# A change to a kernel

A Trainium2 kernel in Tile. Each change is traced through the code before it is run; then its result is given, and at the end why.

## The inputs

From the reference program:

~~~python
kernel_name = 'mk_decoder_preln_d1_seqx_r2_2b562a'
~~~

The reference program's inputs, by name, type and shape:

~~~text
x: float32 [2, 2048, 512]
ctx_1024: float32 [2, 128, 512]
mask_SxS2_bk0: bool [2048, 128]
L0_attn_w_fc: float32 [512, 512]
L0_attn_w_proj: float32 [512, 512]
L0_attn_ln_g: float32 [512]
L0_attn_ln_b: float32 [512]
L0_xattn_Wq: float32 [512, 1024]
L0_xattn_Wk: float32 [512, 1024]
L0_xattn_Wv: float32 [512, 1024]
L0_xattn_Wo: float32 [1024, 512]
L0_ffn_gate_w: float32 [512, 32]
L0_ffn_shared_gate_w: float32 [512, 1024]
L0_ffn_shared_up_w: float32 [512, 1024]
L0_ffn_shared_down_w: float32 [1024, 512]
L0_ffn_routed_gate_w: float32 [32, 512, 1024]
L0_ffn_routed_up_w: float32 [32, 512, 1024]
L0_ffn_routed_down_w: float32 [32, 1024, 512]
~~~

## The kernel

This version passes the check below. Parts that the changes do not touch are left out, as marked.

~~~python
import concourse.bass as bass
import concourse.tile as tile
from concourse import mybir
from contextlib import ExitStack, contextmanager
from itertools import chain, cycle
from concourse.bass import ds
F32 = mybir.dt.float32
FR = mybir.dt.float32r
BF = mybir.dt.bfloat16
I32 = mybir.dt.int32
U32 = mybir.dt.uint32
U8 = mybir.dt.uint8
A = mybir.AluOpType
AF = mybir.ActivationFunctionType
AX = mybir.AxisListType
EN = mybir.EngineType
PSUM = bass.MemoryType.PSUM
DRAM = bass.MemoryType.DRAM
T = 4096
C = 512
E = 32
FI = 1024
EPS = 1e-5
FLT_MAX = 3.4028234663852886e38
CAP = [448, 384] + [256] * 5 + [192] * 4 + [128] * 13 + [64] * 8
BLOCKS = [-(-c // 128) for c in CAP]
BASE = [sum(BLOCKS[:r]) for r in range(E)]
NB = sum(BLOCKS)
NOV = 64
NBLK = NB + NOV
PAIRS = 3
def f32(ap):
    return ap.bitcast(F32)
class Ctx:
    SLOTS = {"A": 8, "B": 8, "C": 6, "D": 6, "E": 4, "F": 8, "G": 4, "H": 3, "I": 2, "J": 2, "K": 2}
    def __init__(self, tc, stack):
        self.tc, self.nc = tc, tc.nc
        enter = stack.enter_context
        self.c = enter(tc.tile_pool(name="c", bufs=1))
        self.sm = enter(tc.tile_pool(name="sm", bufs=3))
        self.raw = enter(tc.tile_pool(name="raw", bufs=6))
        self.W = enter(tc.tile_pool(name="W", bufs=45))
        self.a = enter(tc.tile_pool(name="a", bufs=1))
        self.ps = enter(tc.tile_pool(name="ps", bufs=2, space=PSUM))
    def tile(self, tag, name, dt=F32, shape=(128, 512)):
        return self.a.tile(list(shape), dt, name=name, tag=tag, bufs=self.SLOTS[tag])
    def piece(self, name, shape=(128, 512)):
        return self.W.tile(list(shape), FR, name=name, tag="W")
    def bank(self, tag, name, shape=(128, 512)):
        return self.ps.tile(list(shape), F32, name=name, tag=tag)
    def small(self, name, n=1, dt=F32, bufs=3):
        return self.sm.tile([128, n], dt, name=name, tag=name, bufs=bufs)
    def after(self, *instructions):
        stack = ExitStack()
        for i in instructions:
            stack.enter_context(self.tc.issue_after(i.ins))
        return stack
@contextmanager
def later(g, n):
    g.tc.cur_priority += n
    yield
    g.tc.cur_priority -= n
def split(g, hi, lo, src, lo_engine=None, hi_engine=None):
    if isinstance(lo_engine, cycle):
        lo_engine = next(lo_engine)
    if hi_engine is None:
        g.nc.scalar.copy(hi, src)
    else:
        hi_engine.tensor_copy(hi, src)
    (lo_engine or g.nc.vector).tensor_tensor(lo, src, f32(hi), A.subtract)
def split_steps(g, dram, hi, lo, lo_engine=None):
    for k in range(len(hi)):
        at = 0
        for h, l in zip(hi[k], lo[k]):
            n = h.shape[-1]
            raw = g.raw.tile([128, n], F32, name="raw", tag="raw")
            g.nc.sync.dma_start(raw[:], dram[k * 128:(k + 1) * 128, at:at + n])
            split(g, h, l, raw[:], lo_engine)
            at += n
        if at > 256 or k % 2:
            yield
def weight_steps(g, dram, nk, width, name, lo_engine=None):
    hi, lo = ([[g.piece(name + z)[:] for _ in range(width // 512)] for _ in range(nk)] for z in "hl")
    yield from split_steps(g, dram, hi, lo, lo_engine)
    return hi, lo
def part(w, k, c):
    return w[k][c // 4][:, c % 4 * 128:c % 4 * 128 + 128]
def run(steps):
    try:
        while True:
            next(steps)
    except StopIteration as end:
        return end.value
def rstd(g, var, n, name):
    nc = g.nc
    ve, r0, t, r = (g.small(name + z, n) for z in ("v", "p", "t", "r"))
    nc.vector.tensor_scalar(ve[:], var, EPS, None, A.add)
    g.pow = nc.gpsimd.tensor_tensor(r0[:], ve[:], g.mhalf[:, 0:n], A.pow)
    nc.vector.scalar_tensor_tensor(t[:], r0[:], -0.5, ve[:], A.mult, A.mult)
    nc.vector.tensor_tensor(t[:], t[:], r0[:], A.mult)
    nc.vector.scalar_tensor_tensor(r[:], t[:], 1.5, r0[:], A.add, A.mult)
    return r
def ln_stats(g, xs, name):
    nc = g.nc
    n = len(xs)
    mv = g.sm.tile([128, n, 2], F32, name=name + "m", tag=name + "m")
    for i, x in enumerate(xs):
        s6 = g.small(name + "s", 6)
        nc.vector.bn_stats(s6[:], x)
        nc.vector.bn_aggr(mv[:, i, :], s6[:])
        yield
    return mv, rstd(g, mv[:, :, 1], n, name)
def normalise(g, out, x, mv, rs, i):
    return g.nc.vector.tensor_scalar(out, x, mv[:, i, 0:1], rs[:, i:i + 1], A.subtract, A.mult)
def three(terms):
    (wh, wl), (xh, xl) = terms
    return (wl, xh), (wh, xl), (wh, xh)
def context_steps(g, ctxT, wk, wv, wq, wo, kst, vst):
    nc = g.nc
    pool = nc.gpsimd
    wk2 = yield from weight_steps(g, wk, 4, 1024, "wk", pool)
    ctx = [[g.piece("ctx", (128, 2, 256)) for _ in range(2)] for _ in range(2)]
    c2 = [[c[k // 2][:, k % 2, :] for k in range(4)] for c in ctx]
    yield from split_steps(g, ctxT, *([[c] for c in cs] for cs in c2), pool)
    ks = [g.piece("ks", (128, 2, 256))[:] for _ in range(2)]
    vs = [g.piece("vs", (128, 2, 128))[:] for _ in range(2)]
    for k in ks:
        nc.gpsimd.memset(f32(k), 0.0)
    yield
    for p in range(8):
# ... lines 131 to 144 left out
    for c in range(2):
        v = yield from weight_steps(g, wv[:, c * 512:(c + 1) * 512], 4, 512, "wv", pool)
        for b in range(2):
            o = g.bank("P4", "cv")
# ... lines 149 to 159 left out
            yield
    g.wq2 = yield from weight_steps(g, wq, 4, 1024, "wq", pool)
    g.wo2 = yield from weight_steps(g, wo, 8, 512, "wo", pool)
def stage0(g, x, wfcT, wpT, lnT, x1, background):
    nc = g.nc
    NT = T // 512
    LAG = 7
    gb = g.c.tile([128, 2, 4], F32, name="gb")
    with later(g, 20):
        nc.sync.dma_start(gb[:], lnT)
    ys, qs = {}, {}
    def prep(t):
        rows = [slice(t * 512 + s * 128, t * 512 + s * 128 + 128) for s in range(4)]
        xt = [g.tile("G", "xt") for _ in rows]
        for v, r in zip(xt, rows):
            nc.sync.dma_start(v[:], x[r, :])
        yield
        mv = g.sm.tile([128, 4, 2], F32, name="am", tag="am")
        for i, v in enumerate(xt):
            s6 = g.small("as", 6)
            nc.vector.bn_stats(s6[:], v[:])
            nc.vector.bn_aggr(mv[:, i, :], s6[:])
            yield
        ve, r0, tt, rs, of = (g.small("a" + z, 8) for z in "vptro")
        nc.vector.tensor_scalar(ve[:, 0:4], mv[:, :, 1], EPS, None, A.add)
        nc.vector.tensor_scalar(ve[:, 4:8], mv[:, :, 1], 1.0 + EPS, EPS * EPS, A.mult, A.add)
        power = nc.gpsimd.tensor_tensor(r0[:], ve[:], g.mhalf[:], A.pow)
        nc.vector.scalar_tensor_tensor(tt[:], r0[:], -0.5, ve[:], A.mult, A.mult)
        nc.vector.tensor_tensor(tt[:], tt[:], r0[:], A.mult)
        nc.vector.scalar_tensor_tensor(rs[:], tt[:], 1.5, r0[:], A.add, A.mult)
        mean = mv[:, :, 0].unsqueeze(1).to_broadcast([128, 2, 4])
        nc.vector.scalar_tensor_tensor(of[:].rearrange("p (a n) -> p a n", a=2), mean, -1.0,
                                       rs[:].rearrange("p (a n) -> p a n", a=2), A.mult, A.mult)
        if t > 0:
            yield
        ys[t] = []
        for i, v in enumerate(xt):
            y = g.tile("C", "y")
            if t == 0 and i % 2:
                nc.vector.tensor_scalar(y[:], v[:], mv[:, i, 0:1], rs[:, 4 + i:5 + i], A.subtract, A.mult)
            else:
                nc.scalar.activation(y[:], v[:], AF.Identity, bias=of[:, 4 + i:5 + i], scale=rs[:, 4 + i:5 + i])
            ys[t].append(y)
            if i % 2:
                yield
        sc = g.small("bv", 4)
        nc.vector.tensor_scalar(sc[:], rs[:, 0:4], 1.0, None, A.add)
        for i, v in enumerate(xt):
            with g.after(power):
                nc.gpsimd.tensor_scalar(v[:], v[:], sc[:, i:i + 1], of[:, i:i + 1], A.mult, A.add)
            nc.sync.dma_start(x1[rows[i], :], v[:])
            if i % 2:
                yield
    def prep_head(t, h):
        pt = g.bank("P4", "pt")
        for s in range(4):
            nc.tensor.transpose(pt[:, s * 128:(s + 1) * 128], ys[t][s][:, h * 128:(h + 1) * 128], g.ident)
        g.q = nc.scalar.activation(pt[:], pt[:], AF.Identity, bias=gb[:, 1, h:h + 1], scale=gb[:, 0, h:h + 1])
        qh, ql = g.tile("E", "qh", FR), g.tile("F", "ql", FR)
        split(g, qh[:], ql[:], pt[:])
        qs[t, h] = (qh, ql)
    run(prep(0))
    steps = weight_steps(g, wfcT, 4, 512, "kw", cycle((nc.vector, nc.gpsimd)))
    kw = run(steps)
    prep_head(0, 0)
    prep_head(0, 1)
    with g.after(g.q):
        vw = run(weight_steps(g, wpT, 4, 512, "vw"))
    prep_head(0, 2)
    prep_head(0, 3)
    P, oT, cur = {}, {}, {}
    def av(t, h, kt):
        p = P.pop((t, h, kt))
        if kt == 0:
            cur["o"] = g.bank("P3", "o")
        o = cur["o"]
        j, rb = divmod(kt, 4)
        for n, (w, y) in enumerate(three(([part(v, rb, j) for v in vw], p))):
            nc.tensor.matmul(o[:], w, y[:], start=kt == 0 and n == 0, stop=kt == 15 and n == 2)
        if kt < 15:
            return
        oT[h] = g.tile("D", "oT")
        nc.scalar.copy(oT[h][:], o[:])
        if h < 3:
            return
        for s in range(4):
            rows = x1[t * 512 + s * 128:t * 512 + s * 128 + 128, :]
            b = g.tile("IJ"[s % 2] if t < NT - 1 else "G", "b")
# ... lines 248 to 252 left out
            nc.sync.dma_start(rows, b[:])
    steps = [(t, h, kt) for t in range(NT) for h in range(4) for kt in range(16)]
    marks = []
    for i, (t, h, kt) in enumerate(steps):
        if h == 0 and kt == 2 and t + 1 < NT:
            todo = prep(t + 1)
            next(todo)
        if t + 1 < NT and (h > 0 or kt > 6) and kt % 2:
            with g.after(*marks):
                next(todo, None)
        if t > 0 and h > 0 and kt % 8 == 6:
            with g.after(*marks):
                next(background, None)
        if h > 0 and t + 1 < NT and kt == 12:
            prep_head(t + 1, h - 1)
# ... lines 268 to 270 left out
        j, rb = divmod(kt, 4)
        for n, (w, y) in enumerate(three(([part(k, j, rb) for k in kw], qs[t, h]))):
            nc.tensor.matmul(s[:], w, y[:], start=n == 0, stop=n == 2)
        if i >= LAG:
            av(*steps[i - LAG])
        r = g.tile("K", "rl")
        m0 = nc.scalar.activation(r[:], s[:], AF.Relu)
        apart = i % 8 in (1, 3, 5, 6, 7)
        p = g.tile("H", "p") if apart else s
# ... lines 280 to 283 left out
        ph, pl = g.tile("A", "ph", FR), g.tile("B", "pl", FR)
        split(g, ph[:], pl[:], p[:], nc.gpsimd if apart else None, nc.vector if i % 8 == 2 else None)
        P[t, h, kt] = (ph, pl)
    run(background)
    for st in steps[len(steps) - LAG:]:
        av(*st)
def place(t):
    at = t // 4 * 4 + t % 2 * 2 + t % 4 // 2
    return slice(at * 256, at * 256 + 256)
def stage1(g, x1, mask, kst, vst, gate, x2, zT, zF, xs, ef, background):
    nc = g.nc
    NT = T // 256
    yT, Q, PP, PT, V, Z = {}, {}, {}, {}, {}, {}
    def transposed(rows, name, tags="BBEF", banks=("P4", "P4")):
        hi, lo = [], []
        for c in range(2):
            pt = g.bank(banks[c], "tr", (128, 2, 256))
            for k in range(2):
                for s in range(2):
                    nc.tensor.transpose(pt[:, k, s * 128:(s + 1) * 128], rows[s][:, (2 * c + k) * 128:(2 * c + k + 1) * 128], g.ident)
            hi.append(g.tile(tags[c], name + "h", FR, (128, 2, 256)))
            lo.append(g.tile(tags[2 + c], name + "l", FR, (128, 2, 256)))
            split(g, hi[c][:], lo[c][:], pt[:])
        return hi, lo
    def prep(t):
        xt = []
        for s in range(2):
            v = g.raw.tile([128, 512], F32, name="xt", tag="raw")
            nc.sync.dma_start(v[:], x1[t * 256 + s * 128:t * 256 + s * 128 + 128, :])
            xt.append(v)
        mk = g.a.tile([128, 2, 128], U8, name="mk", tag="mk", bufs=2)
        tm = t % 8
        nc.sync.dma_start(mk[:].rearrange("p a n -> p (a n)").bitcast(I32), mask[:, tm * 64:tm * 64 + 64])
        yield
        mv, rs = run(ln_stats(g, [v[:] for v in xt], "a"))
        of = g.small("aof", 2)
        nc.vector.scalar_tensor_tensor(of[:], mv[:, :, 0], -1.0, rs[:], A.mult, A.mult)
        for i, v in enumerate(xt):
            nc.scalar.activation(v[:], v[:], AF.Identity, bias=of[:, i:i + 1], scale=rs[:, i:i + 1])
        m = g.a.tile([128, 2, 128], F32, name="m", tag="m", bufs=2)
        nc.vector.tensor_scalar(m[:], mk[:], 1.0, FLT_MAX, A.subtract, A.mult)
        yield
        yT[t] = (*transposed(xt, "y", banks=("P4", "P4") if t else ("P1", "P2")), m)
    with g.after(*g.marks):
        run(prep(0))
    wq2, wo2 = g.wq2, g.wo2
    kt = [g.piece("kt", (128, 2, 256)) for _ in range(8)]
    vt = [g.piece("vt", (128, 2, 2, 128)) for _ in range(4)]
    gw = g.tile("C", "gw", FR, (128, 4, 2 * E))
    graw = g.raw.tile([128, 4, E], F32, name="graw", tag="raw")
    nc.sync.dma_start(graw[:], gate)
    split(g, gw[:, :, 0:E], gw[:, :, E:2 * E], graw[:])
    def load_k(b, q4):
        for p in (2 * q4, 2 * q4 + 1):
            nc.sync.dma_start(f32(kt[p][:]), kst[b, :, p, :, :])
    def load_v(b, q4):
        nc.sync.dma_start(f32(vt[q4][:]), vst[b, :, 2 * q4:2 * q4 + 2, :, :])
    for q4 in range(4):
        load_k(0, q4)
        load_v(0, q4)
    def queries(t, q4):
        hi, lo, m = yT[t]
        o = g.bank("P2", "q", (128, 2, 256))
        for i in range(2):
            p = 2 * q4 + i
            n = 0
            for k in range(4):
                for w, y in three((wq2, (hi, lo))):
                    nc.tensor.matmul(o[:, i, :], part(w, k, p), y[k // 2][:, k % 2, :], start=n == 0, stop=n == 11)
                    n += 1
        qh, ql = g.tile("J", "qh", FR, (128, 2, 256)), g.tile("K", "ql", FR, (128, 2, 256))
        split(g, qh[:], ql[:], o[:])
        Q[t, q4] = (qh, ql)
    def scores(t, q4):
        q2 = Q.pop((t, q4))
        m = yT[t][2]
        out = []
        for s in range(2):
            o = g.bank("P3", "sc")
            for i in range(2):
                p = 2 * q4 + i
                for n, (kk, q) in enumerate(three(((kt[p][:, 0, :], kt[p][:, 1, :]), q2))):
                    nc.tensor.matmul(o[:, i * 256:(i + 1) * 256], q[:, i, s * 128:(s + 1) * 128], kk, start=n == 0, stop=n == 2)
            e = g.tile("A", "e")
            mn, su, ri = (g.small(z, 4, bufs=6) for z in ("mn", "su", "ri"))
            for h in range(4):
                hs = slice(h * 128, (h + 1) * 128)
                nc.vector.tensor_tensor_reduce(out=e[:, hs], in0=o[:, hs], in1=m[:, s, :], scale=-0.125, scalar=FLT_MAX,
                                               op0=A.add, op1=A.min, accum_out=mn[:, h:h + 1])
            with later(g, 40):
                for h in range(4):
                    hs = slice(h * 128, (h + 1) * 128)
                    nc.scalar.activation(e[:, hs], e[:, hs], AF.Exp, bias=mn[:, h:h + 1], scale=-1.0, accum_out=su[:, h:h + 1])
                nc.vector.reciprocal(ri[:], su[:])
                e4 = e[:].rearrange("p (h n) -> p h n", h=4)
                nc.gpsimd.tensor_tensor(e4, e4, ri[:].unsqueeze(2).to_broadcast([128, 4, 128]), A.mult)
            out.append(e)
        PP[t, q4] = out
    def turn(t, q4):
        e = PP.pop((t, q4))
        PT[t, q4] = []
        for i in range(2):
            pt = g.bank("P4", "pt", (128, 2, 256))
            for h in range(2):
                for s in range(2):
                    hs = slice((2 * i + h) * 128, (2 * i + h + 1) * 128)
                    nc.tensor.transpose(pt[:, h, s * 128:(s + 1) * 128], e[s][:, hs], g.ident)
            p2 = g.tile("HB"[i], "ph", FR, (128, 2, 256)), g.tile("IA"[i], "pl", FR, (128, 2, 256))
            split(g, p2[0][:], p2[1][:], pt[:])
            PT[t, q4].append(p2)
    def values(t, q4, h):
        p2 = PT[t, q4]
        if h == 0:
            V[t, q4] = g.raw.tile([128, 2, 256], F32, name="v", tag="raw")
        v = V[t, q4]
        av = g.bank("P2", "av", (128, 2, 256))
        for i in range(2):
            for n, x_ in enumerate(p2[i][::-1]):
                nc.tensor.matmul(av[:, i, :], vt[q4][:, i, h, :], x_[:, h, :], start=n == 0, stop=n == 1)
        at, other = slice(64 * h, 64 * h + 64), slice(64 - 64 * h, 128 - 64 * h)
        nc.scalar.copy(v[at], av[other])
        nc.vector.tensor_tensor(v[at], av[at], v[at], A.add)
        if h == 0:
            return
        del PT[t, q4]
        vh, vl = g.tile("C", "vh", FR, (128, 2, 256)), g.tile("D", "vl", FR, (128, 2, 256))
        split(g, vh[:], vl[:], v[:], nc.gpsimd)
        V[t, q4] = (vh, vl)
    def outputs(t, q4):
        if q4 == 0:
            Z[t] = [g.bank("P1", "wo") for _ in range(2)]
        v2 = V.pop((t, q4))
        for s in range(2):
            for i in range(2):
                p = 2 * q4 + i
                for n, (w, y) in enumerate(three((wo2, v2))):
                    nc.tensor.matmul(Z[t][s][:], y[:, i, s * 128:(s + 1) * 128], w[p][0], start=p == 0 and n == 0, stop=p == 7 and n == 2)
    def finish(t):
        z = []
        rows = [slice(t * 256 + s * 128, t * 256 + s * 128 + 128) for s in range(2)]
        for s in range(2):
            v = g.tile("G", "xr")
# ... lines 426 to 431 left out
        yield
        mv, rs = run(ln_stats(g, [v[:] for v in z], "b"))
        for i, v in enumerate(z):
            if t >= NT - 2:
                z[i] = g.W.tile([128, 512], F32, name="zn", tag="W")
            normalise(g, z[i][:], v[:], mv, rs, i)
        yield
        z2 = transposed(z, "z", "BBEF" if t < NT - 2 else "JJKK")
# ... lines 440 to 442 left out
        with later(g, 40):
            for c in range(2 if t > 3 else 0):
                v = g.tile("D", "zf", F32, (128, 2, 256))
                nc.gpsimd.tensor_tensor(v[:], f32(z2[0][c][:]), f32(z2[1][c][:]), A.add)
                nc.sync.dma_start(zF[:, 2 * c:2 * c + 2, place(t)], v[:])
        yield
# ... lines 449 to 454 left out
        ls = g.a.tile([2 * E, 256], F32, name="ls", tag="ls", bufs=1)
# ... lines 456 to 460 left out
        l = g.sm.tile([128, 2, E], F32, name="l", tag="l", bufs=2)
        nc.vector.tensor_copy(l[:], lg[:, :, E:2 * E])
        nc.vector.tensor_tensor(l[:], lg[:, :, 0:E], l[:], A.add)
        m8 = g.sm.tile([128, 2, 8], F32, name="m8", tag="m8")
        i8 = g.sm.tile([128, 2, 8], U32, name="i8", tag="i8")
# ... lines 466 to 473 left out
        for s in range(2):
            nc.scalar.activation(z[s][:], z[s][:], AF.Copy, scale=sg[:, s:s + 1])
            nc.sync.dma_start(xs[rows[s], :], z[s][:])
    steps = [(t, q4) for t in range(NT) for q4 in range(4)]
    pre, post = {}, {}
    def at(i):
        return steps[i] if 0 <= i < len(steps) else None
    def go(d, k, make):
        if 0 <= k < NT:
            if k not in d:
                d[k] = make(k)
            next(d[k], None)
    for _ in range(2):
        go(pre, 1, prep)
    queries(0, 0)
    for i in range(4 * NT + 12):
        if at(i):
            scores(*at(i))
            if at(i)[0] == NT // 2 - 1:
                load_k(1, i % 4)
        if at(i - 2):
            turn(*at(i - 2))
        if at(i - 3):
            values(*at(i - 3), 0)
        if at(i + 1):
            queries(*at(i + 1))
        if at(i - 5):
            outputs(*at(i - 5))
        if at(i - 3):
            values(*at(i - 3), 1)
            if at(i - 3)[0] == NT // 2 - 1:
                load_v(1, at(i - 3)[1])
        if i % 4 != 1:
            go(pre, (i + 2) // 4 + 1, prep)
        for after in (7, 8, 8, 9, 10, 11):
            if i >= after and (i - after) % 4 == 0:
                go(post, (i - after) // 4, finish)
        for _ in range({4 * NT - 2: 5, 4 * NT + 2: 3}.get(i, 0)):
            next(background)
    run(background)
def bc(ap, axis, n):
    k = ap.shape[-1]
    return ap.unsqueeze(axis).to_broadcast([128, n, k] if axis == 1 else [128, k, n])
def route(g, ef, tab, tri, lists, ids, plan, idx):
    nc = g.nc
    V = nc.vector
    room = []
    def small(name, dt=F32, n=E):
        if not room or room[-1][1] + n > 512:
            room.append([g.raw.tile([128, 512], F32, name="small", tag="raw"), 0])
        v, at = room[-1]
        room[-1][1] += n
        return v[:, at:at + n].bitcast(dt)
    def big(name, tag="K"):
        return g.tile(tag, "R_" + name, BF, (128, E, E))
    def table(name, a, b, op, c=None, op2=None, tag="K"):
        w = big(name, tag)
        V.tensor_tensor(w[:], a, b, op)
        if c is not None:
            V.tensor_tensor(w[:], w[:], c, op2)
        return w
    def total(out, w):
        V.tensor_reduce(out, w, AX.X, A.add)
    consts = g.a.tile([128, 256], F32, name="consts", tag="m", bufs=2)
# ... lines 538 to 540 left out
    tri32 = g.tile("K", "tri32", F32, (128, 256))
    nc.sync.dma_start(tri32[:], tri)
    trib = g.tile("K", "trib", BF, (128, 256))
    V.tensor_copy(trib[:], tri32[:])
    yield
    oh = table("oh", bc(io, 1, E), bc(ef[:], 2, E), A.is_equal, tag="J")
    run, n = oh, 1
    while n < E:
        to = big("run", "JK"[n in (1, 4, 16)])
        nc.scalar.copy(to[:, 0:n, :], run[:, 0:n, :])
        V.tensor_tensor(to[:, n:E, :], run[:, n:E, :], run[:, 0:E - n, :], A.add)
        run, n = to, 2 * n
        yield
    pos = [g.tile("G", "pos", F32, (128, 16, E)) for _ in range(2)]
    for hf in range(2):
        o = g.bank("P4", "rt", (128, 16, E))
        first = 1 - hf
        for w, x, t in ((0, oh, 0), (128, run, -1)):
            k = first if w else 0
            nc.tensor.matmul(o[:, k:, :].rearrange("p t e -> p (t e)"), trib[:, w:w + 128],
                             x[:, 16 * hf + t + k:16 * hf + 16 + t, :].rearrange("p t e -> p (t e)"),
# ... lines 562 to 564 left out
    o = g.bank("P4", "rt", (128, E))
    nc.tensor.matmul(o[:], trib[:, 128:256], run[:, E - 1, :], start=True, stop=True)
    tot, key, rank = small("tot"), small("key"), small("rank")
    V.tensor_copy(tot[:], o[:])
    yield
    V.tensor_scalar(key[:], tot[:], float(E), None, A.mult)
    V.tensor_tensor(key[:], key[:], io, A.subtract)
    total(rank[:], table("gt", bc(key[:], 1, E), bc(key[:], 2, E), A.is_gt)[:])
    yield
# ... lines 574 to 581 left out
    over, oi, nov = small("over"), small("oi", I32), small("nov", n=1)
    V.tensor_tensor(over[:], tot[:], cap[:], A.subtract)
    V.tensor_scalar(over[:], over[:], 0.0, 127.0, A.max, A.add)
    V.tensor_copy(oi[:], over[:])
# ... lines 586 to 601 left out
    V.tensor_scalar(diff[:], ovs[:], float(NB), None, A.add)
    V.tensor_tensor(diff[:], diff[:], base[:], A.subtract)
    for hf in range(2):
        ts = slice(hf * 16, hf * 16 + 16)
        shape = [128, 16, E]
        capb, diffb, baseb = (v[:].unsqueeze(1).to_broadcast(shape) for v in (cap, diff, base))
        sel = g.tile("K", "sel", F32, (128, 16, E))
        past = g.tile("K", "past", F32, (128, 16, E))
        yield
        V.tensor_tensor(sel[:], pos[hf][:], capb, A.is_ge)
        V.tensor_tensor(past[:], sel[:], capb, A.mult)
        V.tensor_tensor(pos[hf][:], pos[hf][:], past[:], A.subtract)
        yield
        V.tensor_tensor(sel[:], sel[:], diffb, A.mult)
# ... lines 616 to 622 left out
    pi, hi = small("pi", I32), small("hi", I32)
# ... lines 624 to 637 left out
    for t in range(E):
        nc.gpsimd.indirect_dma_start(out=flat[t % 4], out_offset=bass.IndirectOffsetOnAxis(ap=dst[:, t:t + 1], axis=0),
                                     in_=toki[:, t:t + 1], in_offset=None)
        if t % 2:
            yield
    parts = []
    for v in lists:
        parts.append(g.W.tile([128, NBLK], I32, name="list", tag="W"))
# ... lines 646 to 651 left out
def shared_weights(g, wg, wu, wd):
    g.sw = {}
    for name, w in (("g", wg), ("u", wu)):
        g.sw[name] = o = [[], []]
        for k in range(4):
            if k % 2 == 0:
                pair = [g.piece("sw", (128, 2, 256)) for _ in range(2)]
            for z in range(2):
                o[z].append([g.piece("sw")[:], pair[z][:, k % 2, :]])
            yield from split_steps(g, w[k * 128:k * 128 + 128, 0:768], o[0][k:], o[1][k:])
    g.sw["d"] = yield from weight_steps(g, wd[0:768, :], 6, 512, "sd")
PRODUCTS = {1: (0, "A11", "B11"), 2: (0, "A12", "B21"), 3: (2, "S4", "B22"), 4: (1, "A22", "T4"),
            5: (2, "S1", "T1"), 6: (1, "S2", "T2"), 7: (1, "S3", "T3")}
TURN = (1, 6, 5, 7, 2, 4, 3)
INPUTS = {"A11": "EEEE", "S2": "FFFF", "S1": "FFFF", "S3": "AAAA", "A12": "AAAA", "A22": "BBBB", "S4": "BBBB"}
def sums(g, zF, G, out, engine):
# ... lines 668 to 670 left out
    for j in range(2):
        a = {}
        for half in range(2):
            for c in range(2):
                a[half, c] = v = g.W.tile([128, 512], F32, name="zs", tag="W")
# ... lines 676 to 679 left out
        engine.tensor_tensor(s1[:], s1[:], s3[:], A.add)
        engine.tensor_tensor(s3[:], s2[:], s3[:], A.subtract)
        yield
        engine.tensor_tensor(s2[:], s1[:], s2[:], A.subtract)
        engine.tensor_tensor(s4[:], s4[:], s2[:], A.subtract)
        for n, v in zip("1234", (s1, s2, s3, s4)):
            out["S" + n].append(v)
        yield
class Pairs:
    def __init__(self, g, sgu, wS):
        self.g, self.sgu, self.wS, self.engine = g, sgu, wS, g.nc.vector
    def raw(self, p, k):
        v = self.g.raw.tile([128, 512], F32, name="raw", tag="raw")
        self.g.nc.sync.dma_start(v[:], self.sgu[p, k])
        return v
    def put(self, v, p=None, n=None):
        g = self.g
        hi, lo = g.piece("swh"), g.piece("swl")
        split(g, hi[:], lo[:], v[:], self.engine)
        if n is not None:
            for i, x in enumerate((hi, lo)):
                g.nc.sync.dma_start(self.wS[p, n - 1, i], f32(x[:]))
        return hi, lo
    def minus(self, out, x, y):
        self.engine.tensor_tensor(out[:], x[:], y[:], A.subtract)
    def sums(self, p):
        b12, b22 = self.raw(p, 1), self.raw(p, 3)
        t3 = self.g.raw.tile([128, 512], F32, name="raw", tag="raw")
# ... lines 708 to 720 left out
        yield
    def steps(self, p, w):
        for n in TURN:
            b = PRODUCTS[n][2]
            if b[0] == "B":
                w[b] = self.put(self.raw(p, "11 12 21 22".split().index(b[1:])))
            else:
                w[b] = self.g.piece("swh"), self.g.piece("swl")
                for i in range(2):
                    self.g.nc.sync.dma_start(f32(w[b][i][:]), self.wS[p, int(b[1]) - 1, i])
            yield
def down_weights(g, wd, p, w):
    for c in range(2):
        raw = g.raw.tile([128, 512], F32, name="raw", tag="raw")
        g.nc.sync.dma_start(raw[:], wd[(2 * p + c) * 128:(2 * p + c + 1) * 128, :])
        w[c] = g.piece("dwh"), g.piece("dwl")
        split(g, w[c][0][:], w[c][1][:], raw[:], g.nc.gpsimd)
        yield
def z_tiles(g, name):
    tags = iter(INPUTS[name])
    return [[g.tile(next(tags), "z", FR) for _ in range(2)] for _ in range(2)]
def load_z(g, zT, SUM, G, name, engine):
    z = z_tiles(g, name)
    for j in range(2):
        if name[0] == "S":
            split(g, z[j][0][:], z[j][1][:], SUM[name][j][:], engine)
            continue
        at = G * 1024 + (int(name[1]) - 1) * 512
        for i in range(2):
            g.nc.sync.dma_start(f32(z[j][i][:]), zT[i, :, (int(name[2]) - 1) * 2 + j, at:at + 512])
    return z
def shared(g, zT, zF, x2, out, pairs, wd, routing, rest, rest_weights):
    nc = g.nc
    NG = T // 1024
    Z, H, ACC, SUM = {}, {}, {}, {}
    def plain_up(t, c, z):
# ... lines 757 to 765 left out
        s = g.tile("H", "s")
        nc.scalar.activation(s[:], o[0][:], AF.Silu)
        nc.vector.tensor_tensor(o[1][:], o[1][:], s[:], A.mult)
        hh, hl = g.tile("C", "hh", FR), g.tile("D", "hl", FR)
        split(g, hh[:], hl[:], o[1][:])
        H[t, c] = (hh, hl)
    def plain_down(t, s):
        o = g.bank("P1" if t == 0 and s > 1 else "P4", "d")
        for c in range(2 * PAIRS):
            for n, (w, y) in enumerate(three((g.sw["d"], H[t, c]))):
                nc.tensor.matmul(o[:], y[:, s * 128:(s + 1) * 128], w[c][0], start=c == 0 and n == 0, stop=c == 2 * PAIRS - 1 and n == 2)
        b = g.tile("I", "b")
        nc.sync.dma_start(b[:], x2[rows(0, t, s), :])
        nc.vector.tensor_tensor(b[:], o[:], b[:], A.add)
        nc.sync.dma_start(out[rows(0, t, s), :], b[:])
    def rows(G, half, s):
        at = (4 * G + s // 2 * 2 + half) * 256 + s % 2 * 128
        return slice(at, at + 128)
    def up(G, p, w, between):
# ... lines 785 to 788 left out
        def gate_or_up(x, v, s, half, c):
            if x == 0:
                nc.scalar.activation(s[:], v, AF.Silu)
                return
            engine = nc.gpsimd if (half, c) == (1, 1) else nc.vector
            engine.tensor_tensor(v, v, s[:], A.mult)
            hh, hl = g.tile("C", "hh", FR), g.tile("D", "hl", FR)
            split(g, hh[:], hl[:], v, engine)
            H[G, p, half, c] = hh, hl
        for n in TURN:
            at, a, b = PRODUCTS[n]
            for x in range(2):
                o = banks[at][x]
                for j in range(2):
                    wj = [v[:, x * 256 + j * 128:x * 256 + j * 128 + 128] for v in w[b]]
                    for m, (y, z) in enumerate(three((wj, [v[:] for v in Z[a][j]]))):
                        nc.tensor.matmul(o[:], y, z, start=(at, x) not in begun, stop=j == 1 and m == 2, skip_group_check=True)
                        begun.add((at, x))
                if n == 1:
                    P1[x] = g.tile("G", "p1")
                    nc.scalar.copy(P1[x][:], o[:])
                elif n == 6:
                    U2[x] = g.tile("H", "u2")
                    nc.vector.tensor_tensor(U2[x][:], o[:], P1[x][:], A.add)
                elif n == 7:
                    U3[x] = g.tile("I", "u3")
# ... lines 815 to 820 left out
                elif n == 2:
                    if x == 0:
                        new.append(g.tile("H", "s"))
# ... lines 824 to 831 left out
    def down(G, p, w, half, s):
# ... lines 833 to 837 left out
        if p == 0:
            ACC[half, s] = g.W.tile([128, 512], F32, name="acc", tag="W")
# ... lines 840 to 845 left out
    parts = sums(g, zF, 1, SUM, nc.vector)
    ahead = chain(pairs.sums(0), pairs.sums(1), pairs.steps(0, w))
    for t in range(2):
        z = [[g.tile(("EF", "AB")[t][i], f"z{i}", FR) for _ in range(4)] for i in range(2)]
# ... lines 850 to 852 left out
        for c in range(2 * PAIRS):
# ... lines 854 to 856 left out
            plain_up(t, c, z)
            if t == 1 or c > 1:
                next(ahead, None)
                if t == 1 and c < 3:
                    next(ahead, None)
            if t == 1:
                next(parts, None)
    for n in TURN:
        a = PRODUCTS[n][1]
        Z[a] = load_z(g, zT, SUM, 1, a, nc.vector)
        next(ahead, None)
    run(ahead)
    pairs.engine = nc.gpsimd
    steps = [(G, p) for G in range(1, NG) for p in range(PAIRS)]
    before, parts = [lambda s=s: plain_down(1, s) for s in range(4)], None
    for n, (G, p) in enumerate(steps):
        last = n + 1 == len(steps)
        if p == PAIRS - 2 and G + 1 < NG:
            parts = sums(g, zF, G + 1, SUM, nc.gpsimd)
        wn = {}
        ahead = rest_weights if last else pairs.steps(steps[n + 1][1], wn)
        behind = down_weights(g, wd, p, w)
        more = pairs.sums(2) if n == 0 else None
        def between(a):
            next(ahead, None)
            if len(before) < 5:
                next(behind, None)
            if parts:
                next(parts, None)
            if p == PAIRS - 1 and G + 1 < NG:
                Z[a] = load_z(g, zT, SUM, G + 1, a, nc.gpsimd)
            if before:
                before.pop(0)()
            if more:
                next(more, None)
            next(routing, None)
        up(G, p, w, between)
        while before:
            before.pop(0)()
        for _ in ahead:
            pass
        before = [lambda a=(G, p, w, half, s): down(*a) for half in (1, 0) for s in range(4)]
        w = wn
    run(routing)
    rest.load(0)
    while before:
        before.pop(0)()
def rest_weights(g, wg, wu, wd):
    g.rest = {}
    for name, w in (("g", wg), ("u", wu)):
        g.rest[name] = o = [[], []]
        for z in range(2):
            t = [g.piece("rw", (128, 2, 256)) for _ in range(2)]
            o[z] += [[t[k // 2][:, k % 2, :]] for k in range(4)]
        yield from split_steps(g, w[:, 256 * PAIRS:], *o)
    g.rest["d"] = yield from weight_steps(g, wd[256 * PAIRS:, :], 2, 512, "rd")
class Rest:
    def __init__(self, g, zT, out):
        self.g, self.zT, self.out = g, zT, out
        self.Z, self.S, self.H = {}, {}, {}
    def load(self, b):
        g, nc = self.g, self.g.nc
        z = []
        for c in range(2):
            z.append([])
            for i in range(2):
                v = g.tile("E", "z", FR, (128, 2, 256))
                nc.sync.dma_start(f32(v[:]), self.zT[i, :, 2 * c:2 * c + 2, place(b)])
                z[c].append(v)
        self.Z[b] = z
    def product(self, b, which, tag):
        g, nc = self.g, self.g.nc
        p = g.bank(tag, which, (128, 2, 256))
        for i in range(2):
            n = 0
            for k in range(4):
                for w, x in three((g.rest[which], self.Z[b][k // 2])):
                    nc.tensor.matmul(p[:, i, :], part(w, k, i), x[:, k % 2, :], start=n == 0, stop=n == 11)
                    n += 1
        return p
    def gate(self, b):
        g, nc = self.g, self.g.nc
        p = self.product(b, "g", "P2")
        s = g.tile("G", "s", F32, (128, 2, 256))
        nc.scalar.activation(s[:], p[:], AF.Silu)
        self.S[b] = s
    def up(self, b):
        g, nc = self.g, self.g.nc
        p = self.product(b, "u", "P3")
        s = self.S.pop(b)
        nc.vector.tensor_tensor(s[:], p[:], s[:], A.mult)
        hh, hl = g.tile("C", "hh", FR, (128, 2, 256)), g.tile("D", "hl", FR, (128, 2, 256))
        split(g, hh[:], hl[:], s[:])
        self.H[b] = hh, hl
        del self.Z[b]
    def down(self, b):
        g, nc = self.g, self.g.nc
        h = self.H.pop(b)
        for j in range(2):
# ... lines 956 to 961 left out
            v = g.tile("I", "v")
            nc.scalar.copy(v[:], o[:])
            nc.gpsimd.dma_start(self.out[b * 256 + j * 128:b * 256 + j * 128 + 128, :], v[:], accum_op=A.add)
def routed(g, xs, rest, plan, idx, wg, wu, wd, out):
    nc = g.nc
    big = [r for r in range(E) if CAP[r] > 128]
    one = [r for r in range(E) if CAP[r] == 128]
    half = [r for r in range(E) if CAP[r] == 64]
    order = []
    while big or one or half:
        few = half[:1] + one[:1] if half else one[:2]
        order += big[:1] + few
        big, one, half = big[1:], [r for r in one if r not in few], half[1:]
    X, S, HT, W = {}, {}, {}, {}
    turns = {"u": cycle("W"), "d": cycle("A" * 8 + "B" * 8), "raw": cycle("rFrFFrFrFFrFrF")}
    def raw_tile():
        tag = next(turns["raw"])
        return g.raw.tile([128, 512], F32, name="raw", tag="raw") if tag == "r" else g.tile(tag, "raw")
    def piece(name, which):
        tag = next(turns["d" if which == "d" else "u"])
        return g.piece(name)[:] if tag == "W" else g.tile(tag, name, FR)[:]
    def load(r, which):
        if r not in W:
            W[r] = {"e": nc.values_load(plan[0:1, r:r + 1], engines=[EN.SP], min_val=0, max_val=E - 1)}
        src, width = {"g": (wg, 1024), "u": (wu, 1024), "d": (wd, 512)}[which]
        m = src[ds(W[r]["e"], 1), :, :].rearrange("o k d -> (o k) d")
        hi, lo = [None] * 8, [None] * 8
        for n in range(8):
            k = n if width == 512 else 2 * n % 8 + n // 4
            hi[k], lo[k] = piece("rh", which), piece("rl", which)
            raw = raw_tile()
            rows, cols = (k, 0) if width == 512 else (k // 2, k % 2)
            nc.sync.dma_start(raw[:], m[rows * 128:(rows + 1) * 128, cols * 512:(cols + 1) * 512])
            split(g, hi[k], lo[k], raw[:])
        W[r][which] = hi, lo
    def gather(b, r, m):
        X[b] = []
        for j in range(-(-m // 128)):
            x = g.tile("H", "x")
            rows = slice(0, min(m, 128))
            nc.gpsimd.indirect_dma_start(out=x[rows], out_offset=None, in_=xs,
                                         in_offset=bass.IndirectOffsetOnAxis(ap=idx[rows, b + j:b + j + 1], axis=0))
            X[b].append(x)
    def turned(x, m, bank, tags):
        for k in range(4):
            nc.tensor.transpose(bank[:, k * m:(k + 1) * m], x[0:m, k * 128:(k + 1) * 128], g.ident[0:m, 0:m])
        hi = g.tile(tags[0], "th", FR, (128, 4, 128))
        if m == 64:
            split(g, hi[:, :, 0:64], hi[:, :, 64:128], bank[:, 0:256].rearrange("p (k n) -> p k n", k=4))
            return (hi,)
        lo = g.tile(tags[1], "tl", FR, (128, 4, 128))
        split(g, hi[:], lo[:], bank[:].rearrange("p (k n) -> p k n", k=4))
        return hi, lo
    def turn(b, r, m, tag="P1"):
        x = X.pop(b)
        if m < 256:
            X[b] = turned(x[0], m, g.bank(tag, "pt"), "JK")
            return
        X[b] = []
        for c in range(2):
            pt = g.bank("P4", "pt", (128, 2, 256))
            for k in range(2):
                for j in range(2):
                    nc.tensor.transpose(pt[:, k, j * 128:(j + 1) * 128], x[j][:, (2 * c + k) * 128:(2 * c + k + 1) * 128], g.ident)
            hi, lo = g.tile("J", "th", FR, (128, 2, 256)), g.tile("K", "tl", FR, (128, 2, 256))
            split(g, hi[:], lo[:], pt[:])
            X[b].append((hi, lo))
    def product(p, x, w):
        n, last = 0, len(x) * (1 + len(x[0][0])) - 1
        for (xk, k), wk in zip(x, w):
            terms = three((wk, xk)) if len(xk) == 2 else [(v, xk[0]) for v in wk[::-1]]
            for v, y in terms:
                nc.tensor.matmul(p[:], y[:, k, :], v, start=n == 0, stop=n == last)
                n += 1
    def up_product(b, r, which, tag):
        hi, lo = W[r][which]
        for n in range(2):
            p = g.bank(tag, which)
            product(p, [(X[b], k) for k in range(4)], [(hi[2 * k + n], lo[2 * k + n]) for k in range(4)])
            yield p
    def both(out, p, n=0):
        at, other = slice(64 * n, 64 * n + 64), slice(64 - 64 * n, 128 - 64 * n)
        nc.scalar.copy(out[at], p[other])
        nc.vector.tensor_tensor(out[at], p[at], out[at], A.add)
    def gate(b, r, m):
        S[b] = []
        for n, p in enumerate(up_product(b, r, "g", "P2")):
            if m == 64:
                if n == 0:
                    S[b].append(g.tile("G", "s"))
                both(S[b][0], p, n)
            else:
                s = g.tile("G", "s")
# ... lines 1055 to 1058 left out
    def up(b, r, m):
        if m == 64:
            u = g.tile("D", "u")
            for n, p in enumerate(up_product(b, r, "u", "P3")):
                both(u, p, n)
            s = S[b][0]
            nc.vector.tensor_tensor(s[:], u[:], s[:], A.mult)
            return
        for s, p in zip(S[b], up_product(b, r, "u", "P3")):
            nc.vector.tensor_tensor(s[:], p[:], s[:], A.mult)
    def hidden(b, r, part):
        if part == 0:
            HT[b] = []
        for q in (2 * part, 2 * part + 1):
            o = []
            for which, tag in (("g", "P2"), ("u", "P3")):
                p = g.bank(tag, which, (128, 2, 256))
                for i in range(2):
                    cols = slice((2 * q + i) % 4 * 128, (2 * q + i) % 4 * 128 + 128)
                    n = 0
                    for k in range(4):
                        piece = 2 * k + q // 2
                        for w, x in three((W[r][which], X[b][k // 2])):
                            nc.tensor.matmul(p[:, i, :], w[piece][:, cols], x[:, k % 2, :], start=n == 0, stop=n == 11)
                            n += 1
                o.append(p)
            s = g.tile("G", "s", F32, (128, 2, 256))
            nc.scalar.activation(s[:], o[0][:], AF.Silu)
            nc.vector.tensor_tensor(s[:], o[1][:], s[:], A.mult)
            hh, hl = g.tile("C", "hh", FR, (128, 2, 256)), g.tile("D", "hl", FR, (128, 2, 256))
            split(g, hh[:], hl[:], s[:])
            HT[b].append((hh, hl))
    def turn_h(b, r, m):
        if m == 64:
# ... lines 1093 to 1097 left out
            for n in range(2):
                h = g.tile("C", "th", FR, (128, 4, 128))
# ... lines 1100 to 1103 left out
    def down(b, r, m):
        h = HT.pop(b)
        hi, lo = W[r]["d"]
        for j in range(-(-m // 128)):
# ... lines 1108 to 1116 left out
            v = g.tile("I", "v")
# ... lines 1118 to 1121 left out
            rows = slice(0, min(m, 128))
            nc.gpsimd.indirect_dma_start(out=out, out_offset=bass.IndirectOffsetOnAxis(ap=idx[rows, b + j:b + j + 1], axis=0),
                                         in_=v[rows], in_offset=None, bounds_check=T - 1, oob_is_err=False, compute_op=A.add)
    left = [(b, None, 256) for b in range(T // 256)]
    blocks = [left.pop(0)]
    for r in order:
        at = 0
        while at < CAP[r]:
            m = next(m for m in (256, 128, 64) if at + m <= CAP[r])
            blocks.append((BASE[r] + at // 128, r, m))
            at += m
        if CAP[r] != 128 and left:
            blocks.append(left.pop(0))
    blocks += left
    nxt = dict(zip(order, order[1:]))
    def prepare(b, r, m):
        if r is None:
            if b > 0:
                rest.load(b)
        else:
            gather(b, r, m)
    def first(b, r, m):
        if r is None:
            rest.gate(b)
        elif m < 256:
            gate(b, r, m)
        else:
            hidden(b, r, 0)
    def second(b, r, m):
        if r is None:
            rest.up(b)
        elif m < 256:
            up(b, r, m)
        else:
            hidden(b, r, 1)
    def third(b, r, m):
        if r is None:
            rest.down(b)
        else:
            down(b, r, m)
    def turn_x(b, r, m, *tag):
        if r is not None:
            turn(b, r, m, *tag)
    def turn_hidden(b, r, m):
        if r is not None:
            turn_h(b, r, m)
    with later(g, -200):
        prepare(*blocks[0])
        prepare(*blocks[1])
        turn_x(*blocks[0], "P3")
    for w in "gud":
        load(order[0], w)
    for i, block in enumerate(blocks):
        b, r, m = block
        last = r is not None and (i + 1 == len(blocks) or blocks[i + 1][1] != r)
        if i + 2 < len(blocks):
            prepare(*blocks[i + 2])
# ... lines 1179 to 1195 left out
def overflow(g, xs, plan, ids, wg, wu, wd, out):
    nc, tc = g.nc, g.tc
    with tc.tile_pool(name="a4", bufs=1) as a, tc.tile_pool(name="ps4", bufs=1, space=PSUM) as ps:
        n = nc.values_load(plan[0:1, 96:97], min_val=0, max_val=NOV)
        with tc.For_i(0, n, 1) as i:
            e = nc.values_load(plan[0:1, ds(i + 32, 1)], engines=[EN.SP], min_val=0, max_val=E - 1)
            ix = a.tile([128, 1], I32, name="ix")
            nc.sync.dma_start(ix[:], ids[:, ds(i + NB, 1)])
            w = []
            for src, nk, width in ((wg, 4, 1024), (wu, 4, 1024), (wd, 8, 512)):
                v = a.tile([128, nk, width], F32, name=f"w{len(w)}")
                nc.sync.dma_start(v[:], src[ds(e, 1), :, :].rearrange("o (k p) d -> p (o k) d", p=128))
                w.append(v)
            x = a.tile([128, C], F32, name="x")
            nc.gpsimd.indirect_dma_start(out=x[:], out_offset=None, in_=xs,
                                         in_offset=bass.IndirectOffsetOnAxis(ap=ix[:, 0:1], axis=0))
            pt = ps.tile([128, 512], F32, name="pt")
            for k in range(4):
                nc.tensor.transpose(pt[:, k * 128:(k + 1) * 128], x[:, k * 128:(k + 1) * 128], g.ident)
            xT = a.tile([128, 512], F32, name="xT")
            nc.vector.tensor_copy(xT[:], pt[:])
            h = a.tile([128, 2, 512], F32, name="h")
            for c in range(2):
                o = []
                for j in range(2):
                    p = ps.tile([128, 512], F32, name=f"p{j}{c}")
# ... lines 1222 to 1226 left out
            ht = a.tile([128, 2, 512], F32, name="ht")
            for c in range(2):
                p = ps.tile([128, 512], F32, name=f"q{c}")
# ... lines 1230 to 1232 left out
            p = ps.tile([128, 512], F32, name="dn")
            for k in range(8):
                nc.tensor.matmul(p[:], ht[:, k // 4, (k % 4) * 128:(k % 4 + 1) * 128], w[2][:, k, :], start=k == 0, stop=k == 7)
            v = a.tile([128, 512], F32, name="v")
# ... lines 1237 to 1239 left out
def constants():
    import numpy as np
    tab = np.zeros((128, 160), np.float32)
    tab[:, 0:64] = np.arange(64)
    tab[:, 64:96] = BASE
    tab[:, 96:128] = CAP
    tab[:, 128:160] = np.arange(32)[None, :] * 128 + np.arange(128)[:, None]
    tri = np.ones((128, 256), np.float32)
    tri[:, 0:128] = np.triu(np.ones((128, 128), np.float32), 1)
    return {"tab": tab, "tri": tri, "ident": np.eye(128, dtype=np.float32)}
def build(tc, I, out):
    from contextlib import ExitStack
    nc = tc.nc
    with ExitStack() as outer:
        const = outer.enter_context(tc.tile_pool(name="k", bufs=1))
        d = outer.enter_context(tc.tile_pool(name="dr", bufs=1, space=DRAM))
        ident = const.tile([128, 128], F32, name="ident")
        plan = const.tile([128, 97], I32, name="plan")
        kst = d.tile([2, 128, 8, 2, 256], F32, name="kst")
        vst = d.tile([2, 128, 8, 2, 128], F32, name="vst")
        x1 = d.tile([T, C], F32, name="x1")
        x2 = d.tile([T, C], F32, name="x2")
        zT = d.tile([2, 128, 4, T], F32, name="zT")
        zF = d.tile([128, 4, T], F32, name="zF")
        wS = d.tile([PAIRS, 4, 2, 128, 512], F32, name="wS")
        xs = d.tile([T + 1, C], F32, name="xs")
        ids = d.tile([128, NBLK], I32, name="ids")
        lists = [d.tile([128, NBLK], I32, name=f"list{n}") for n in range(4)]
        with ExitStack() as inner:
            g = Ctx(tc, inner)
            g.ident = ident[:]
            g.mhalf = g.c.tile([128, 8], F32, name="mhalf")
            nc.gpsimd.memset(g.mhalf[:], -0.5)
            ef = g.c.tile([128, E], F32, name="ef")
            idx = g.c.tile([128, NB], I32, name="idx")
            with later(g, 20):
                nc.sync.dma_start(ident[:], I["ident"])
                empty = g.tile("A", "empty", I32, (128, NBLK))
                nc.gpsimd.memset(empty[:], T)
                for v in lists:
                    nc.sync.dma_start(v[:], empty[:])
            stage0(g, I["x"], I["wfcT"], I["wpT"], I["lnT"], x1,
                   context_steps(g, I["ctxT"], I["wk"], I["wv"], I["wq"], I["wo"], kst, vst))
            zero = g.c.tile([128, 4], F32, name="zero")
            nc.gpsimd.memset(zero[:], 0.0)
            nc.sync.dma_start(xs[T:T + 1, :].rearrange("o (p k) -> (o p) k", p=128), zero[:])
            stage1(g, x1, I["mask"], kst, vst, I["gate"], x2, zT, zF, xs, ef, shared_weights(g, I["sg"], I["su"], I["sd"]))
            rest = Rest(g, zT, out)
            shared(g, zT, zF, x2, out, Pairs(g, I["sgu"], wS), I["sd"],
                   route(g, ef, I["tab"], I["tri"], lists, ids, plan, idx), rest, rest_weights(g, I["sg"], I["su"], I["sd"]))
            routed(g, xs[:], rest, plan, idx, I["rg"], I["ru"], I["rd"], out)
        g.tc = tc
        overflow(g, xs[:], plan, ids, I["rg"], I["ru"], I["rd"], out)
def kernel(x, ctx_1024, mask_SxS2_bk0, L0_attn_w_fc, L0_attn_w_proj, L0_attn_ln_g, L0_attn_ln_b, L0_xattn_Wq, L0_xattn_Wk,
# ... lines 1294 to 1298 left out
    def arr(a):
        return np.ascontiguousarray(a)
# ... lines 1301 to 1317 left out
    I = {k: nc.dram_tensor(f"in_{k}", a.shape, mybir.dt.from_np(a.dtype), kind="ExternalInput").ap() for k, a in arrays.items()}
    out = nc.dram_tensor("out_0_dram", (T, C), F32, kind="ExternalOutput").ap()
# ... lines 1320 to 1324 left out
~~~

## The check

Each version is built for the chip and then run in the instruction-level simulator with its race detector on. The run must end, and the outputs must be finite and agree with the reference within bounds. A version can fail by a data race, a semaphore race, a deadlock, NaN or inf, wrong values, a read of memory that it has not written, or a refusal by the build. The simulator fills memory that was never written with NaN and refuses most reads of bytes that still belong to an earlier tile. Tile gives a tile its slot at its first write; tiles of one tag take their slots in the order in which the code first writes them, while other ready work may be reordered; a deadlock over slots is found when the kernel is built.

## Change 1, to the kernel above

~~~diff
--- before.py
+++ after.py
@@ -32,7 +32,7 @@
 def f32(ap):
     return ap.bitcast(F32)
 class Ctx:
-    SLOTS = {"A": 8, "B": 8, "C": 6, "D": 6, "E": 4, "F": 8, "G": 4, "H": 3, "I": 2, "J": 2, "K": 2}
+    SLOTS = {"A": 8, "B": 8, "C": 6, "D": 6, "E": 4, "F": 8, "G": 4, "H": 3, "I": 2, "J": 3, "K": 3}
     def __init__(self, tc, stack):
         self.tc, self.nc = tc, tc.nc
         enter = stack.enter_context
~~~

### Trace

1. The diff has one hunk, in `Ctx.SLOTS`. "J" goes from 2 to 3 and "K" from 2 to 3. It touches the `bufs` of those two tags in pool `a` (SBUF). No PSUM tag, semaphore, shape, index or instruction changes.

2. Users of the tags, from the printed lines:
   - stage0: `r = g.tile("K", "rl")`, and `b = g.tile("IJ"[s % 2] ...)`.
   - stage1: `qh`/`ql` in `queries`, and `"JJKK"` in `finish` for the last two t.
   - route: `big`, `tri32`, `trib`, `sel`, `past`.
   - routed: `th`/`tl` in `turned` and `turn`.

   The largest is 512 x 4 = 2048 B per partition; `big` is 32 x 32 x 2 = 2048 B as well. Each new slot therefore costs 2048 B, and the two together add 4096 B.

3. Can a third slot break an order? In stage0 the first three `rl` tiles take K0, K1, K2, and the fourth waits for the release of K0. With two slots the third waited. A middle trip, step 100, takes whichever K slot is free, after an earlier tile is released; so does the last, step 511. Every reuse still waits for all accessors of the old tile. A third slot only removes waits, and each wait removed guarded bytes that are now separate.

4. Does anything rely on two tiles of J or K sharing bytes? In route, `run, n = to, 2 * n` holds its own tile: `oh` is in J, n=1 takes K, n=2 takes J, n=4 takes K, n=8 takes J, n=16 takes K. Each copy writes `to[:, 0:n, :]` and each add writes `to[:, n:E, :]`, so the whole tile is filled whichever slot it gets. No read leans on leftover contents, so the suspicion of an unwritten read ends there.

5. Could a deadlock over slots appear? `transposed(z, "z", ... "JJKK")` takes two J and two K, after the last `queries` tiles. With three slots, every first write that found a free slot before still finds one, in the same code order. J and K gain no new user.

6. Space remains, added per partition with 32 B padding:
   - `W`: 45 x 2048 = 92160. `raw`: 6 x 2048 = 12288.
   - `a`, SLOTS before: 8+8+6+6+4+8+4+3+2+2+2 = 53, and 53 x 2048 = 108544. Also `mk` 2 x 256 = 512, `m` 2 x 1024 = 2048, `ls` 1024. Total 112128.
   - `k`: `ident` 512, `plan` 388 padded to 416. Total 928.
   - `c`: `gb` 32, `mhalf` 32, `ef` 128, `idx` with NB = 4+3+10+8+13+8 = 46, so 184 padded to 192, `zero` 32. Total 416.
   - `sm`: fourteen tags of 3 x 32 (as, av, ap, at, ar, ao, am, aof, bv, bm, bs, bp, bt, br) = 1344; `mn`, `su`, `ri` 3 x 6 x 32 = 576; `l` 512; `m8` and `i8` 192 each. Total 2816.

   Sum before: 92160 + 12288 + 112128 + 928 + 416 + 2816 = 220736 B. Sum after: 224832 B. Small tiles in the omitted part of `finish`, such as the one behind `sg`, come on top.

7. Against which limit? The Trainium skill's SBUF page gives 224 KiB active, 229376 B, and about 208 KiB, 212992 B, after 16 KiB of descriptor scratch. The passing version already needs 220736 B, so the reserve in this build must be at most 229376 - 220736 = 8640 B, less the unseen small tiles. The lines of `kernel` that create `nc` and could set that reserve are left out. After the change the reserve may be at most 4544 B, less the unseen tiles. A reserve of 8 KiB fits before (448 B over) and not after; one of 4 KiB fits both, barely.

8. `overflow` opens `a4` and `ps4` after the `inner` stack closes, so the larger `a` does not add to its total. PSUM is unchanged: four tags of two banks make eight.

9. Weighing: no ordering, slot or initialisation fault follows from the change. The only fault found is allocation: 4096 B more in a layout already past the 208 KiB figure, while gpsimd DMAs (`indirect_dma_start`, `accum_op=A.add`) still need a descriptor reserve. The reserve's size is not printed, so this is not certain. If the allocation fits, the riskiest access is the third `rl` write, closed by the tile's own slot and release. The forecast is a build refusal for lack of SBUF, with a pass as the close alternative.

Verdict before the run: the build refuses it (chance of passing: 42 in 100).

### Result

The version was refused by the build.

~~~text
ValueError: Not enough space for pool "a" with 113.5 kb per partition, max_allocated=0 in MemoryType.SB. There was 109.6875 kb per partition left
  Pool allocated at kernel.py:43
  line 1321, in kernel: build(tc, I, out)
  line 1253, in build: with ExitStack() as outer:
~~~

## Trying a fix

Steps 6 and 9 found this. Pool "a" asks 113.5 kb, the 116224 B of 112128 plus 4096; 109.6875 kb, 112320 B, remained. The repair frees 3904 B: two F slots, whose eight-tile peak is S1 plus S2; J and K hold one tile each instead.

~~~diff
--- before.py
+++ after.py
@@ -33,5 +33,5 @@
     return ap.bitcast(F32)
 class Ctx:
-    SLOTS = {"A": 8, "B": 8, "C": 6, "D": 6, "E": 4, "F": 8, "G": 4, "H": 3, "I": 2, "J": 3, "K": 3}
+    SLOTS = {"A": 8, "B": 8, "C": 6, "D": 6, "E": 4, "F": 6, "G": 4, "H": 3, "I": 2, "J": 3, "K": 3}
     def __init__(self, tc, stack):
         self.tc, self.nc = tc, tc.nc
@@ -664,5 +664,5 @@
             5: (2, "S1", "T1"), 6: (1, "S2", "T2"), 7: (1, "S3", "T3")}
 TURN = (1, 6, 5, 7, 2, 4, 3)
-INPUTS = {"A11": "EEEE", "S2": "FFFF", "S1": "FFFF", "S3": "AAAA", "A12": "AAAA", "A22": "BBBB", "S4": "BBBB"}
+INPUTS = {"A11": "EEEE", "S2": "FFFJ", "S1": "FFFK", "S3": "AAAA", "A12": "AAAA", "A22": "BBBB", "S4": "BBBB"}
 def sums(g, zF, G, out, engine):
     nc = g.nc
~~~

Pool "a" returns to 53 slots and 112128 B, 192 B under the limit. In shared, S1 and S2 hold six F, one J and one K, leaving route the two slots of J and K that it had before. The printed users of F elsewhere need at most four live tiles, or short-lived raw tiles. The remaining risk is a slot deadlock from a left-out user of F, J or K; a pass is likely. Chance of passing: 86 in 100.

The patched version passed the check.

The pass confirms that pool "a", back at 112128 B, fits, and that no slot deadlock, race or wrong value was found; it was not run on a chip. The patch cures the fault for the check and keeps three slots for J and K. It frees 4096 B, not the 3904 B that the text before the patch names; 3904 B is what was missing. It gives up two F slots, and in `shared` the third J and K slots go to `Z`, so `route` gains none. The two hunks were not tested apart.

## Why change 1 failed

The rule that decides is in the build's message: a pool's whole per-partition size, every tag's slots at the size of its largest tile, must fit in what is left in SBUF. The slot sizes come from the code. Before the change the pool fitted with 192 B to spare, so even one extra slot of 2048 B needed 1856 B freed, for instance in this pool or in another one open at the same time.

On a chip. The build refuses this version, so no program exists and nothing reaches a chip.

The trace in hindsight. The forecast was right. Steps 6 and 9 decided it, with the slot cost and the pool total that they count.

Step 7 left the limit open, since the lines of `kernel` that could set the reserve are left out. The result settles it: 112320 B were left for `a`. With the 108608 B that step 6 counts in the other pools, at least 220928 B are usable, more than the 212992 B of the SBUF page. The message does not print how the rest is divided.

The refused version never ran, so it did not test steps 3 to 5, on reuse, contents and deadlock. The patched version did run with three slots for J and K, and its pass agrees with them, though with fewer F slots and another tag for two of the `z` tiles.

To carry over. When a change raises the slot count of an SBUF tag, multiply the added slots by the largest tile of that tag and compare the sum with the bytes left beside all pools open at the same time. Here 192 B were left, so not even one slot of 2048 B could be added without freeing bytes elsewhere.
